# A change to a kernel

A Trainium2 kernel in Tile for eight cores. Each change is traced through the code before it is run; then its result is given, and at the end why.

## The inputs

From the reference program:

~~~python
kernel_name = 'mk_xattn_ffn_d1_seqx_r8_02c0a2'
~~~

The reference program's inputs, by name, type and shape, before any split over the cores:

~~~text
x: bfloat16 [4, 256, 128]
ctx_512: bfloat16 [4, 64, 64]
L0_xattn_Wk: bfloat16 [128, 128]
L0_xattn_bk: bfloat16 [128]
L0_xattn_Wq: bfloat16 [128, 128]
L0_xattn_bq: bfloat16 [128]
L0_xattn_Wv: bfloat16 [128, 128]
L0_xattn_bv: bfloat16 [128]
L0_xattn_Wck: bfloat16 [64, 128]
L0_xattn_bck: bfloat16 [128]
L0_xattn_Wcq: bfloat16 [128, 128]
L0_xattn_bcq: bfloat16 [128]
L0_xattn_Wcv: bfloat16 [64, 128]
L0_xattn_bcv: bfloat16 [128]
L0_xattn_Wp: bfloat16 [128, 128]
L0_xattn_bp: bfloat16 [128]
L0_ffn_Wr: bfloat16 [128, 32]
L0_ffn_br: bfloat16 [32]
L0_ffn_Wg_s: bfloat16 [128, 64]
L0_ffn_bg_s: bfloat16 [64]
L0_ffn_Wu_s: bfloat16 [128, 64]
L0_ffn_bu_s: bfloat16 [64]
L0_ffn_Wd_s: bfloat16 [64, 128]
L0_ffn_bd_s: bfloat16 [128]
L0_ffn_Wg: bfloat16 [32, 128, 64]
L0_ffn_bg: bfloat16 [32, 64]
L0_ffn_Wu: bfloat16 [32, 128, 64]
L0_ffn_bu: bfloat16 [32, 64]
L0_ffn_Wd: bfloat16 [32, 64, 128]
L0_ffn_bd: bfloat16 [32, 128]
~~~

## The kernel

This version passes the check below.

~~~python
import ml_dtypes
import numpy as np
from concourse import bass, mybir
from concourse.libnrt import PhysicalAddress, get_dma_mask_from_physical
from concourse.replica_groups import logical_to_physical_core_id
ACT = mybir.ActivationFunctionType
ALU = mybir.AluOpType
AX = mybir.AxisListType
BF = mybir.dt.bfloat16
F32 = mybir.dt.float32
NE = 8
EPS = 1e-5
P_ = "L0_xattn_"
F_ = "L0_ffn_"
def input_shard_spec():
    batch = ("core_a", "core_b")
    return {"x": (batch, None, None), "ctx_512": (batch, None, None)}
def parity_table():
    t = np.zeros((8, 128, 386), np.float32)
    for r in range(8):
        a = r % 2
        t[r, :, 0:128] = np.eye(128) * (1 - a)
        t[r, :, 128:256] = np.eye(128) * a
        row, q = np.arange(128)[:, None], np.arange(64)[None, :]
        pp, z = 32 * (row // 64) + row % 32, row // 32 % 2
        m = pp <= q - (z > a)
        t[r, :, 256:320] = m
        t[r, :, 320:384] = np.roll(m, 64, axis=0)
        t[r, :, 384 + a] = 1
    return t.astype(ml_dtypes.bfloat16)
def static_table():
    t = np.zeros((128, 260), np.float32)
    t[:, 0:128] = np.eye(128)
    t[:, 132:260] = np.eye(128)[:, np.r_[0:64, 96:128, 64:96]]
    for hh in range(4):
        t[:, 128 + hh] = (np.arange(128) % 32) // 8 == hh
    return t.astype(ml_dtypes.bfloat16)
def kernel(tc, ins, outs):
    nc = tc.nc
    PE, V, A, G, SP = nc.tensor, nc.vector, nc.scalar, nc.gpsimd, nc.sync
    out = outs[0]
    ptab = nc.inline_tensor(parity_table(), name="ptab")
    stab = nc.inline_tensor(static_table(), name="stab")
    X, F = (lambda n: ins[P_ + n]), (lambda n: ins[F_ + n])
    with (
        tc.sbuf_pool(name="w", bufs=1) as wp,
        tc.psum_pool(name="ps", bufs=1) as ps,
        tc.manual_schedule(),
    ):
        def sb(shape, name, dt=BF):
            return wp.tile(shape, dt, name=name)
        def pt(bank, shape, name, dt=F32):
            return ps.tile(shape, dt, name=name, offset=2048 * bank)
        def load(eng, src, shape, name):
            t = sb(shape, name)
            eng.dma_start(out=t[:], in_=src)
            return t
        def mm(o, l, r, start=True, stop=True, **kw):
            return PE.matmul(o, lhsT=l, rhs=r, start=start, stop=stop, **kw)
        def acc(o, l, r, start=False):
            mm(o, l, r, start, True, skip_group_check=True)
        ones = sb([128, 128], "ones")
        V.memset(ones[:], 1.0)
        ctx = sb([128, 128], "ctx")
        V.memset(ctx[:], 0.0)
        wq2 = sb([128, 2, 128], "wq2")
        V.memset(wq2[:], 0.0)
        rows = sb([128, 1312], "rows")
        V.memset(rows[:, 0:512], 0.0)
        V.memset(rows[:, 512:1312], 0.0)
        wc2 = sb([128, 2, 128], "wc2")
        V.memset(wc2[64:128], 0.0)
        wgu = sb([128, 2, 128], "wgu")
        V.memset(wgu[:, :, 64:128], 0.0)
        wds = sb([128, 128], "wds")
        V.memset(wds[64:128], 0.0)
        x_sb = load(SP, ins["x"][0].rearrange("(p a) c -> p a c", a=2), [128, 2, 128], "x_sb")
        A.preload_act_table_set("abs_reciprocal_sqrt_and_small")
        pid = A.partition_id()
        A.dma_start(out=wq2[:, bass.ds(pid % 2, 1), :], in_=X("Wq")[:, :].unsqueeze(1))
        ct = load(A, ptab[bass.ds(pid, 1), :, :].rearrange("o p f -> p (o f)"), [128, 386], "ct")
        SP.dma_start(out=ctx[0:64, 0:64], in_=ins["ctx_512"][0])
        st = load(SP, stab[:, :], [128, 260], "st")
        wk = load(SP, X("Wk")[:, :], [128, 128], "wk")
        SP.dma_start(out=wc2[0:64, 0, :], in_=X("Wck")[:, :])
        wcq = load(SP, X("Wcq")[:, :], [128, 128], "wcq")
        wv = load(SP, X("Wv")[:, :], [128, 128], "wv")
        SP.dma_start(out=wc2[0:64, 1, :], in_=X("Wcv")[:, :])
        R = {}
        off = 0
        for n, k in [(P_ + "bq", 128), (P_ + "bk", 128), (P_ + "bcq", 128), (P_ + "bck", 128),
                     (P_ + "bv", 128), (P_ + "bcv", 128), (P_ + "bp", 128),
                     (F_ + "bg_s", 128), (F_ + "bu_s", 128), (F_ + "bd_s", 128), (F_ + "br", 32)]:
            R[n] = rows[:, off : off + k]
            off += k
        def load_row(n):
            k = ins[n].shape[0]
            G.dma_start(out=R[n][0:1, 0:k], in_=ins[n].rearrange("(o n) -> o n", o=1))
        for n in ("bq", "bk", "bcq", "bck", "bv", "bcv", "bp"):
            load_row(P_ + n)
        for n in ("br", "bg_s", "bu_s", "bd_s"):
            load_row(F_ + n)
        bd4 = sb([128, 128], "bd4")
        G.dma_start(out=bd4[:], in_=F("bd")[:, :].unsqueeze(1).to_broadcast([32, 4, 128]))
        wg = sb([128, 32, 64], "wg")
        wu = sb([128, 32, 64], "wu")
        def load_half(t, n, e):
            SP.dma_start(out=t[:, e : e + 16, :], in_=F(n)[e : e + 16].rearrange("e c i -> c e i"))
        load_half(wg, "Wg", 0)
        bgu = sb([128, 8, 16], "bgu")
        V.memset(bgu[:, 2:8], 0.0)
        for z, n in enumerate(("bg", "bu")):
            SP.dma_start(out=bgu[:, z, :], in_=F(n).rearrange("e i -> (e i)").rearrange("(p k) -> p k", k=16))
        load_half(wg, "Wg", 16)
        wpj = load(SP, X("Wp")[:, :], [128, 128], "wpj")
        wr = load(SP, F("Wr")[:, :], [128, 32], "wr")
        load_half(wu, "Wu", 0)
        SP.dma_start(out=wgu[:, 0, 0:64], in_=F("Wg_s")[:, :])
        SP.dma_start(out=wgu[:, 1, 0:64], in_=F("Wu_s")[:, :])
        SP.dma_start(out=wds[0:64, :], in_=F("Wd_s")[:, :])
        load_half(wu, "Wu", 16)
        wd = load(SP, F("Wd").rearrange("e i c -> (e i) c").rearrange("(p k) c -> p k c", k=16), [128, 16, 128], "wd")
        P = sb([128, 16, 4, 64], "P")
        G.memset(P[:, 8:16, 2, :], 0.0)
        every = sb([128, 8, 128], "every")
        G.memset(every[:], 0.0)
        G.tensor_scalar(bd4[:], bd4[:], 0.25, None, op0=ALU.mult)
        ident = st[:, 0:128]
        hm = st[:, 128:132]
        swap = st[:, 132:260]
        S0, S1 = ct[:, 0:128], ct[:, 128:256]
        mask = ct[:, 256:384].rearrange("p (s q) -> p s q", s=2)
        epst = sb([128, 1], "epst", F32)
        V.memset(epst[:], EPS)
        Pc = sb([128, 16, 64], "Pc")
        va = sb([128, 2, 16, 9], "va")
        vca = sb([128, 8, 2, 9], "vca")
        V.memset(va[:, :, :, 8:9], 1.0)
        V.memset(vca[:], 0.0)
        V.memset(vca[0:64, :, 0, 8:9], 1.0)
        V.memset(vca[64:128, :, 1, 8:9], 1.0)
        st6 = sb([128, 2, 6], "st6", F32)
        mv = sb([128, 2, 2], "mv", F32)
        for a in range(2):
            V.bn_stats(st6[:, a, :], x_sb[:, a, :])
        for a in range(2):
            V.bn_aggr(mv[:, a, :], st6[:, a, :])
        rstd = sb([128, 2], "rstd", F32)
        A.activation(rstd[:], mv[:, :, 1], ACT.Abs_reciprocal_sqrt, bias=epst[:])
        A.preload_act_table_set("exp_and_others")
        xc = sb([128, 2, 128], "xc")
        for a in range(2):
            V.tensor_scalar(xc[:, a, :], x_sb[:, a, :], mv[:, a, 0:1], None, op0=ALU.subtract)
        sume = sb([128, 1], "sume", F32)
        V.memset(sume[:], 2e-9 / 32)
        xn = sb([128, 2, 128], "xn")
        for a in range(2):
            V.tensor_scalar(xn[:, a, :], xc[:, a, :], rstd[:, a : a + 1], None, op0=ALU.mult)
        V.memset(P[:, 0:8, 2, :], 0.0)
        def warm(t, n, k, fresh=False):
            for i in range(n):
                acc(t[:, 512 - k : 512], ones[:], ones[:, 0:1].to_broadcast([128, k]), fresh and i == 0)
        w0 = pt(3, [128, 512], "w0")
        warm(w0, 6, 512, True)
        ctp = pt(5, [128, 128], "ctp", BF)
        PE.transpose(ctp[:], ctx[:], ident)
        ctxT = sb([128, 2, 64], "ctxT")
        A.copy(ctxT[:], ctp[:, 0:64].unsqueeze(1).to_broadcast([128, 2, 64]))
        qp = pt(0, [128, 128], "qp")
        kp = [pt(1, [128, 128], "kp0"), pt(7, [128, 128], "kp1")]
        mm(qp[:], R[P_ + "bq"], ones[:], True, False)
        tp = [pt(3 + z, [128, 4, 32], "tp%d" % z) for z in range(2)]
        xk = sb([128, 2, 2, 2, 32], "xk")
        xq = xk[:].rearrange("p j f z q -> p (j f) z q")
        for z in range(2):
            mm(tp[z][:].rearrange("p a b -> p (a b)"), xn[:, z, :], swap)
        for j in range(2):
            mm(kp[j][:], R[P_ + "bk"], ones[:], True, False)
        for z in range(2):
            V.tensor_copy(xq[:, :, z, :], tp[z][:])
        for z in range(2):
            mm(qp[:], wq2[:, z, :], xq[:, :, z, :], False, z == 1)
        def keys_of(j):
            return xk[:, j].rearrange("p f z q -> p (f z q)")
        for j in range(2):
            mm(kp[j][:], wk[:], keys_of(j), False, True)
        kcp = pt(6, [128, 64], "kcp")
        mm(kcp[:], R[P_ + "bck"], ones[:, 0:64], True, False)
        mm(kcp[:], wc2[:, 0, :], ctxT[:, 0, :], False, True)
        qbd = sb([128, 4, 128], "qbd")
        ownf = sb([128, 2], "ownf", F32)
        V.tensor_copy(ownf[:], ct[:, 384:386])
        qpq = qp[:].rearrange("p (a b) -> p a b", a=4)
        qbq = qbd[:].rearrange("p h (a b) -> p h a b", a=4)
        for c in (slice(1, 3), slice(0, 4, 3)):
            V.tensor_tensor(qbq[:, :, c, :], qpq[:, c, :].unsqueeze(1).to_broadcast([128, 4, 2, 32]),
                            hm.unsqueeze(2).unsqueeze(3).to_broadcast([128, 4, 2, 32]), op=ALU.mult)
        kT = sb([128, 256], "kT")
        A.copy(kT[:, 0:128], kp[0][:])
        A.copy(kT[:, 128:256], kp[1][:])
        wcq2 = sb([128, 2, 128], "wcq2")
        for z in range(2):
            V.tensor_scalar(wcq2[:, z, :], wcq[:], ownf[:, z : z + 1], None, op0=ALU.mult)
        bT = sb([128, 128], "bT")
        scale = float(np.float32(1.0 / np.sqrt(8)))
        E = sb([128, 3, 16, 32], "E")
        def rows_of(g):
            return slice(32 * g, 32 * g + 32)
        def heads(half):
            return slice(8 * half, 8 * half + 8)
        sA = [pt(2, [128, 2, 512], "sA0"), pt(4, [128, 2, 512], "sA1")]
        for j in range(2):
            for g in range(4):
                r = rows_of(g)
                mm(sA[g // 2][:, g % 2, 128 * j : 128 * j + 128].rearrange("p (h q) -> p h q", h=4),
                   kT[r, 128 * j : 128 * j + 128], qbd[r, :, 32 * j + 32 : 32 * j + 64])
        for half in range(2):
            A.activation(E[:, 0:2, heads(half), :].rearrange("p s (g h) q -> p g s (h q)", g=2),
                         sA[half][:, :, 0:256].rearrange("p g (s x) -> p g s x", s=2), ACT.Exp, scale=scale)
        def scores_b(half):
            t = pt((0, 2)[half], [128, 2, 512], "sB%d" % half)
            for j in range(2):
                for g in (2 * half, 2 * half + 1):
                    r = rows_of(g)
                    mm(t[64 * j : 64 * j + 64, g % 2, 256:384].rearrange("p (h q) -> p h q", h=4),
                       kT[r, 192 * j : 192 * j + 64], qbd[r, :, 96 * j : 96 * j + 32])
            for f in range(2):
                for g in (2 * half, 2 * half + 1):
                    r = rows_of(g)
                    mm(t[:, g % 2, 0:256].rearrange("p (h q) -> p h q", h=4)[:, :, 32 * f : 32 * f + 32],
                       kT[r, 0:128], qbd[r, :, 96 - 32 * f : 128 - 32 * f])
            A.activation(E[:, 2, heads(half), :].rearrange("p (g h) q -> p g (h q)", g=2), t[:, :, 256:384], ACT.Exp, scale=scale)
            A.activation(P[:, heads(half), 1, :].rearrange("p (g h) q -> p g h q", g=2),
                         t[:, :, 0:256].rearrange("p g (h q) -> p g h q", h=4), ACT.Exp, scale=scale)
        def scores_c(half):
            t = pt((4, 0)[half], [128, 2, 512], "sC%d" % half)
            if half == 0:
                warm(t[:, 0, :], 4, 256, True)
            for j in range(2):
                for g in (2 * half, 2 * half + 1):
                    r = rows_of(g)
                    mm(t[:, g % 2, 128 * j : 128 * j + 128],
                       kcbd[r, 2 * j : 2 * j + 2, :].rearrange("p a b -> p (a b)"), qcT[r, :])
            A.activation(Pc[:, heads(half), :].rearrange("p (g h) q -> p g (h q)", g=2), t[:, :, 0:256], ACT.Exp, scale=scale)
        def mask_high(half):
            hs = heads(half)
            V.tensor_tensor(P[:, hs, 0:4:3, 32:64], E[:, 0:2, hs, :].rearrange("p s h q -> p h s q"),
                            mask[:, :, 32:64].unsqueeze(1).to_broadcast([128, 8, 2, 32]), op=ALU.mult)
        def mask_low(half):
            hs = heads(half)
            V.tensor_tensor(P[:, hs, 0:4:3, 0:32], E[:, 2, hs, :].unsqueeze(2).to_broadcast([128, 8, 2, 32]),
                            mask[:, :, 0:32].unsqueeze(1).to_broadcast([128, 8, 2, 32]), op=ALU.mult)
        scores_b(0)
        kcbd = sb([128, 4, 64], "kcbd")
        V.tensor_tensor(kcbd[:], kcp[:].unsqueeze(1).to_broadcast([128, 4, 64]),
                        hm.unsqueeze(2).to_broadcast([128, 4, 64]), op=ALU.mult)
        vp = pt(7, [128, 512], "vp")
        for j in range(2):
            v = vp[:, 128 * j : 128 * j + 128]
            acc(v, ones[:], R[P_ + "bv"], j == 0)
            acc(v, keys_of(j), wv[:])
        acc(vp[:, 256:384], ones[:], R[P_ + "bcv"])
        acc(vp[:, 256:384], ctxT[:].rearrange("p a b -> p (a b)"), wc2[:, 1, :])
        qcp = pt(6, [128, 128], "qcp")
        acc(qcp[:], R[P_ + "bcq"], ones[:], True)
        for z in range(2):
            for o, k in ((qcp[:, 0:64], xq[:, 0:2, z, :]), (qcp[:, 64:96], xq[:, 3, z, :]), (qcp[:, 96:128], xq[:, 2, z, :])):
                acc(o, wcq2[:, z, :], k)
        qcT = sb([128, 128], "qcT")
        mask_high(0)
        V.tensor_copy(va[:, :, :, 0:8], vp[:, 0:256].rearrange("p (j h d) -> p j h d", j=2, h=16))
        scores_b(1)
        V.tensor_copy(qcT[:], qcp[:])
        mask_low(0)
        mask_high(1)
        mask_low(1)
        for half in range(2):
            pr = slice(64 * half, 64 * half + 64)
            V.tensor_copy(vca[pr, :, half, 0:8],
                          vp[pr, 256:384].rearrange("p (j two d) -> p j two d", j=8, two=2)[:, :, half, :])
        scores_c(0)
        scores_c(1)
        fin = sb([128, 128], "fin")
        def sums_in_range(rec):
            t1 = sb([128, 32], "t1")
            t2 = sb([128, 32], "t2")
            cnt = sb([128, 1], "cnt", F32)
            junk = sb([128, 32], "junk", F32)
            r = rec[:].rearrange("p a b -> p (a b)")
            V.tensor_scalar(t1[:], r, 1e-30, None, op0=ALU.is_ge)
            V.scalar_tensor_tensor(t2[:], r, 1e25, t1[:], op0=ALU.is_le, op1=ALU.mult)
            cp = pt(6, [128, 32], "cp")
            mm(cp[:], ones[:], t2[:])
            return cp, cnt, junk
        def attend_and_finish(checked):
            ysw = pt(6, [128, 512], "ysw")
            ysf = ysw[:, 0:144].rearrange("p (h d) -> p h d", h=16)
            ycr = pt(5, [128, 16, 9], "ycr")
            x1p = pt(7, [128, 512], "x1p")
            def pv_second(half):
                for h in range(8 * half, 8 * half + 8):
                    acc(ysf[:, h, :], P[:, h, 2:4, :].rearrange("p a b -> p (a b)"), va[:, 1, h, :], h == 0)
            def pv_first(half):
                for h in range(8 * half, 8 * half + 8):
                    acc(ysf[:, h, :], P[:, h, 0:2, :].rearrange("p a b -> p (a b)"), va[:, 0, h, :])
            def pv_cross(half):
                for pr in range(4 * half, 4 * half + 4):
                    acc(ycr[:, 2 * pr : 2 * pr + 2, :].rearrange("p a b -> p (a b)"),
                        Pc[:, 2 * pr : 2 * pr + 2, :].rearrange("p a b -> p (a b)"),
                        vca[:, pr, :, :].rearrange("p a b -> p (a b)"), pr == 0)
            pv_second(0)
            pv_first(0)
            pv_second(1)
            pv_first(1)
            def residual(o):
                acc(o, S0, x_sb[:, 0, :], True)
                acc(o, S1, x_sb[:, 1, :])
                acc(o, ones[:], R[P_ + "bp"])
            residual(x1p[:, 0:128])
            if checked:
                btp = pt(4, [128, 128], "btp")
                mm(btp[:], bgu[:].rearrange("p a b -> p (a b)"), ident)
                A.copy(bT[:], btp[:])
            pv_cross(0)
            pv_cross(1)
            warm(x1p, 2, 256)
            rec = sb([128, 2, 16], "rec", F32)
            yn = sb([128, 2, 16, 8], "yn")
            for z, y in enumerate((ysf, ycr)):
                V.reciprocal(rec[:, z, :], y[:, :, 8])
                V.tensor_tensor(yn[:, z], y[:, :, 0:8], rec[:, z, :].unsqueeze(2).to_broadcast([128, 16, 8]), op=ALU.mult)
            cnt = unsafe = None
            gp, up = {}, {}
            def bias_one(c, z):
                t = pt(((4, 2, 0, 7), (5, 3, 1, 5))[z][c], [128, 512], "gu"[z] + str(c))
                (gp, up)[z][c] = t
                k = 16 * z + 4 * c
                acc(t[:], bT[:], ident[:, k : k + 4].unsqueeze(2).to_broadcast([128, 4, 128]), True)
            def bias(c):
                bias_one(c, 0)
                bias_one(c, 1)
            ytp = [pt(6, [128, 128], "ytp0", BF), pt(3, [128, 128], "ytp1", BF)]
            PE.transpose(ytp[0][:], yn[:, 0].rearrange("p a b -> p (a b)"), ident)
            yT = sb([128, 2, 128], "yT")
            A.copy(yT[:, 0, :], ytp[0][:])
            A.preload_act_table_set("abs_reciprocal_sqrt_and_small")
            bias_one(2, 0)
            warm(x1p, 1, 128)
            PE.transpose(ytp[1][:], yn[:, 1].rearrange("p a b -> p (a b)"), ident)
            bias_one(2, 1)
            if checked:
                cp, cnt, junk = sums_in_range(rec)
            acc(x1p[:, 0:128], yT[:, 0, :], wpj[:])
            V.tensor_copy(yT[:, 1, :], ytp[1][:])
            acc(x1p[:, 0:128], yT[:, 1, :], wpj[:])
            bias(0)
            bias(1)
            s6 = sb([128, 6], "s6", F32)
            mv2 = sb([128, 2], "mv2", F32)
            V.bn_stats(s6[:], x1p[:, 0:128])
            V.bn_aggr(mv2[:], s6[:])
            rs2 = sb([128, 1], "rs2", F32)
            A.activation(rs2[:], mv2[:, 1:2], ACT.Abs_reciprocal_sqrt, bias=epst[:])
            if checked:
                A.activation(junk[:], cp[:], ACT.Copy, accum_out=cnt[:])
            A.preload_act_table_set("silu_and_others")
            xn2 = sb([128, 128], "xn2")
            V.tensor_scalar(xn2[:], x1p[:, 0:128], mv2[:, 0:1], rs2[:], op0=ALU.subtract, op1=ALU.mult)
            xt2 = pt(6, [128, 128], "xt2", BF)
            PE.transpose(xt2[:], xn2[:], ident)
            bias_one(3, 0)
            xT = sb([128, 128], "xT")
            V.tensor_copy(xT[:], xt2[:])
            wgf = wg[:].rearrange("p e i -> p (e i)").rearrange("p (q k) -> p k q", k=16)
            wuf = wu[:].rearrange("p e i -> p (e i)").rearrange("p (q k) -> p k q", k=16)
            sil = sb([128, 16, 128], "sil")
            su = sb([128, 16, 128], "su")
            act = sb([128, 16, 128], "act")
            def fl(z, c):
                return z[:, 4 * c : 4 * c + 4, :].rearrange("p a b -> p (a b)")
            def gate(c):
                for kk in range(4):
                    acc(gp[c][:, 128 * kk : 128 * kk + 128], wgf[:, 4 * c + kk, :], xT[:])
            def upp(c):
                for kk in range(4):
                    acc(up[c][:, 128 * kk : 128 * kk + 128], wuf[:, 4 * c + kk, :], xT[:])
            def silu(c, a=0, b=512):
                A.activation(fl(sil, c)[:, a:b], gp[c][:, a:b], ACT.Silu)
            def su_mul(c, a=0, b=512):
                V.tensor_tensor(fl(su, c)[:, a:b], fl(sil, c)[:, a:b], up[c][:, a:b], op=ALU.mult)
            lgt = pt(6, [128, 32], "lgt")
            lg = lgt[:]
            mm(lg, ones[:], R[F_ + "br"], True, False)
            mm(lg, xT[:], wr[:], False, True)
            top = sb([128, 8], "top", F32)
            V.max(top[:], lg)
            rest = sb([128, 32], "rest", F32)
            V.match_replace(rest[:], top[:], lg, -3.0e38)
            sel = sb([128, 32], "sel", F32)
            V.tensor_scalar(sel[:], rest[:], -1.0e38, None, op0=ALU.is_le)
            def w_mul(c, eng=V, k0=0, k1=4):
                ks = slice(4 * c + k0, 4 * c + k1)
                eng.tensor_tensor(act[:, ks, :], su[:, ks, :], wbc[:].unsqueeze(1).to_broadcast([128, k1 - k0, 128]), op=ALU.mult)
            P2 = G if checked else V
            gate(0)
            silu(0, 0, 256)
            th = sb([128, 32], "th", F32)
            A.activation(th[:], lg, ACT.Tanh, scale=0.5)
            silu(0, 256, 512)
            upp(0)
            su_mul(0, 0, 256)
            wun = sb([128, 32, 4], "wun")
            ssum = sb([128, 1], "ssum", F32)
            V.scalar_tensor_tensor(wun[:], th[:].unsqueeze(2).to_broadcast([128, 32, 4]), 1.0,
                                   sel[:].unsqueeze(2).to_broadcast([128, 32, 4]), op0=ALU.add, op1=ALU.mult)
            su_mul(0, 256, 512)
            gate(1)
            silu(1)
            gate(2)
            silu(2)
            upp(1)
            gate(3)
            wtp = pt(6, [128, 128], "wtp", BF)
            PE.transpose(wtp[:], wun[:].rearrange("p a b -> p (a b)"), ident)
            wbc = sb([128, 128], "wbc")
            A.copy(wbc[:], wtp[:])
            silu(3)
            upp(2)
            w_mul(0, P2)
            su_mul(1)
            w_mul(1, P2, 0, 2)
            bias_one(3, 1)
            upp(3)
            u3 = sb([128, 512], "u3")
            A.copy(u3[:], up[3][:])
            su_mul(2)
            w_mul(1, V, 2, 4)
            w_mul(2)
            shp = pt(6, [128, 256], "shp")
            acc(shp[:, 0:128], R[F_ + "bg_s"], ones[:], True)
            acc(shp[:, 128:256], R[F_ + "bu_s"], ones[:])
            acc(shp[:, 0:128], wgu[:, 0, :], xT[:])
            acc(shp[:, 128:256], wgu[:, 1, :], xT[:])
            ssil = sb([128, 128], "ssil")
            A.activation(ssil[:], shp[:, 0:128], ACT.Silu)
            sjunk = sb([128, 32], "sjunk", F32)
            A.activation(sjunk[:], wun[:, :, 0], ACT.Identity, bias=sume[:], accum_out=ssum[:])
            V.tensor_tensor(fl(su, 3), fl(sil, 3), u3[:], op=ALU.mult)
            if checked:
                unsafe = nc.values_load(
                    cnt[0:1, :].bitcast(mybir.dt.int32),
                    engines=[mybir.EngineType.PE, mybir.EngineType.Activation, mybir.EngineType.DVE],
                    skip_runtime_bounds_check_because="only compared, never an address")
            sact = sb([128, 128], "sact")
            V.tensor_tensor(sact[:], ssil[:], shp[:, 128:256], op=ALU.mult)
            w_mul(3, V, 0, 3)
            w_mul(3, V, 3, 4)
            rinv = sb([128, 1], "rinv", F32)
            V.reciprocal(rinv[:], ssum[:])
            rp = pt(2, [128, 128], "rp")
            acc(rp[:], wbc[:], bd4[:], True)
            def down(c, k0=0, k1=4):
                for k in range(4 * c + k0, 4 * c + k1):
                    acc(rp[:], act[:, k, :], wd[:, k, :])
            shd = pt(3, [128, 128], "shd")
            residual(shd[:])
            for z in range(2):
                acc(shd[:], yT[:, z, :], wpj[:])
            acc(shd[:], ones[:], R[F_ + "bd_s"])
            down(1, 2, 4)
            down(0)
            down(2)
            down(1, 0, 2)
            acc(shd[:], sact[:], wds[:])
            base = sb([128, 128], "base", F32)
            A.copy(base[:], shd[:])
            meet = sb([128, 1], "meet", F32)
            V.tensor_tensor(meet[:], base[:, 127:128], rinv[:], op=ALU.mult)
            down(3)
            V.scalar_tensor_tensor(fin[:], rp[:], rinv[:], base[:], op0=ALU.mult, op1=ALU.add)
            return unsafe
        unsafe = attend_and_finish(True)
        with tc.If(unsafe != 0x45800000):
            mdup = sb([128, 128], "mdup")
            V.tensor_copy(mdup[:, 0:64], mask[:, 0, :])
            V.tensor_copy(mdup[:, 64:96], mask[:, 1, 32:64])
            V.tensor_copy(mdup[:, 96:128], mask[:, 1, 0:32])
            mtp = pt(0, [128, 128], "mtp")
            mm(mtp[:], mdup[:], ident)
            madd = sb([128, 2, 128], "madd", F32)
            BIG = 1e38
            V.memset(madd[0:64, 1, :], -BIG)
            V.memset(madd[64:128, 0, :], 0.0)
            V.tensor_scalar(madd[0:64, 0, :], mtp[0:64], -1.0, BIG, op0=ALU.add, op1=ALU.mult)
            V.tensor_scalar(madd[64:128, 1, :], mtp[64:128], -1.0, BIG, op0=ALU.add, op1=ALU.mult)
            sm = sb([128, 4, 320], "sm", F32)
            mx = sb([128, 2, 4], "mx", F32)
            pb = sb([128, 4, 256], "pb")
            pcb = sb([128, 4, 64], "pcb")
            A.preload_act_table_set("exp_and_others")
            for g in range(4):
                r = rows_of(g)
                sp = pt(0, [128, 4, 256], "sp")
                sc = pt(2, [128, 4, 64], "sc")
                for hh in range(4):
                    mm(sp[:, hh, :], qbd[r, hh, :], kT[r, :])
                mm(sc[:].rearrange("p a b -> p (a b)"), qcT[r, :], kcbd[r].rearrange("p a b -> p (a b)"))
                V.tensor_tensor(sm[:, :, 0:256], sp[:],
                                madd[:].rearrange("p a b -> p (a b)").unsqueeze(1).to_broadcast([128, 4, 256]), op=ALU.add)
                V.reduce_max(mx[:, 0, :], sm[:, :, 0:256], axis=AX.X)
                V.reduce_max(mx[:, 1, :], sc[:], axis=AX.X)
                V.tensor_tensor(sm[:, :, 0:256], sm[:, :, 0:256],
                                mx[:, 0, :].unsqueeze(2).to_broadcast([128, 4, 256]), op=ALU.subtract)
                V.tensor_tensor(sm[:, :, 256:320], sc[:], mx[:, 1, :].unsqueeze(2).to_broadcast([128, 4, 64]), op=ALU.subtract)
                A.activation(pb[:], sm[:, :, 0:256], ACT.Exp, scale=scale)
                A.activation(pcb[:], sm[:, :, 256:320], ACT.Exp, scale=scale)
                tp = pt(3, [128, 4, 2, 128], "tp", BF)
                tcr = pt(4, [128, 4, 64], "tcr", BF)
                for hh in range(4):
                    for j in range(2):
                        PE.transpose(tp[:, hh, j, :], pb[:, hh, 128 * j : 128 * j + 128], ident)
                for j in range(2):
                    PE.transpose(tcr[:, 2 * j : 2 * j + 2, :].rearrange("p a b -> p (a b)"),
                                 pcb[:, 2 * j : 2 * j + 2, :].rearrange("p a b -> p (a b)"), ident)
                hs = slice(4 * g, 4 * g + 4)
                V.tensor_copy(P[:, hs, 0, :], tp[:, :, 0, 0:64])
                for f in range(2):
                    fo, fi = slice(32 * f, 32 * f + 32), slice(96 - 32 * f, 128 - 32 * f)
                    V.tensor_copy(P[:, hs, 1, fo], tp[:, :, 0, fi])
                    V.tensor_copy(P[:, hs, 3, fo], tp[:, :, 1, fi])
                V.tensor_copy(Pc[:, hs, :], tcr[:])
            attend_and_finish(False)
        with tc.collective(replica_groups=[list(range(8))], shared_outs=[every[:]], sems=1) as cc:
            (recv,) = cc.sems
            for arm in tc.SwitchCoreId([mybir.EngineType.Pool]):
                me = arm.logical % 8
                root = logical_to_physical_core_id(arm.logical - me, arm.node_id_4)
                pa = PhysicalAddress.from_phys(root, node_id=arm.node_id_4)
                full = get_dma_mask_from_physical(arm.pa.phys, root)
                bits = [b for b in range(16) if full >> b & 1]
                cc.remote_dma(every[:, me, :], fin[:], remote_sem=recv, pid=pa.pnc, routing_id=pa.rid,
                              dma_engine_mask=sum(1 << b for b in bits[:NE]))
                if me == 0:
                    cc.wait_inc(recv, 8 * NE, acquire=[every[:]])
        SP.dma_start(out=out.rearrange("b (p a) c -> p b (a c)", a=2),
                     in_=every[:].rearrange("p (b a) c -> p b (a c)", a=2))
~~~

## The check

Each version is built for the chip and then run in the instruction-level simulator with its race detector on. The run must end, and the outputs must be finite and agree with the reference within bounds. A version can fail by a data race, a semaphore race, a deadlock, NaN or inf, wrong values, a read of memory that it has not written, or a refusal by the build. The simulator fills memory that was never written with NaN and refuses most reads of bytes that still belong to an earlier tile. Tile gives a tile its slot at its first write; tiles of one tag take their slots in the order in which the code first writes them, while other ready work may be reordered; a deadlock over slots is found when the kernel is built. The race detector takes semaphore waits and drains, with what follows from them, as order. Queue order serves between TensorE's matmuls and transposes, except in the row-tile case below; on another engine it does not order a compute instruction's write after an earlier compute instruction's read, whatever the distance. It also counts as data races, when nothing orders them, two engines on one PSUM bank and 32-partition quadrant, reads included; two matmuls from different row tiles of one tiling mode into one bank and quadrant; and two Pool instructions in which different Q7 cores both read or both write the same 16 partitions, the cores being counted from each operand's start partition. A wait on an engine's compute instruction covers its earlier compute instructions. Most reads of SBUF or PSUM bytes last written under another tensor's name are refused, padding included.

## Change 1, to the kernel above

~~~diff
--- before.py
+++ after.py
@@ -411,11 +411,12 @@
             su_mul(0, 0, 256)
             wun = sb([128, 32, 4], "wun")
             ssum = sb([128, 1], "ssum", F32)
-            V.scalar_tensor_tensor(wun[:], th[:].unsqueeze(2).to_broadcast([128, 32, 4]), 1.0,
+            P2.scalar_tensor_tensor(wun[:], th[:].unsqueeze(2).to_broadcast([128, 32, 4]), 1.0,
                                    sel[:].unsqueeze(2).to_broadcast([128, 32, 4]), op0=ALU.add, op1=ALU.mult)
             su_mul(0, 256, 512)
             gate(1)
-            silu(1)
+            silu(1, 0, 256)
+            silu(1, 256, 512)
             gate(2)
             silu(2)
             upp(1)
@@ -427,7 +428,8 @@
             silu(3)
             upp(2)
             w_mul(0, P2)
-            su_mul(1)
+            su_mul(1, 0, 256)
+            su_mul(1, 256, 512)
             w_mul(1, P2, 0, 2)
             bias_one(3, 1)
             upp(3)
@@ -470,8 +472,8 @@
             down(1, 2, 4)
             down(0)
             down(2)
+            acc(shd[:], sact[:], wds[:])
             down(1, 0, 2)
-            acc(shd[:], sact[:], wds[:])
             base = sb([128, 128], "base", F32)
             A.copy(base[:], shd[:])
             meet = sb([128, 1], "meet", F32)
~~~

### Trace

1. The diff, hunk by hunk.
 - `wun`'s `scalar_tensor_tensor` moves from `V` to `P2`, which is `G` when `checked` and `V` otherwise. It touches SBUF `th`, `sel` and `wun` only.
 - `silu(1)` splits into columns 0:256 and 256:512. It reads `gp[1]` (bank 2) and writes `sil` rows 4..7.
 - `su_mul(1)` splits the same way. It reads `up[1]` (bank 3) and `sil`, and writes `su` rows 4..7.
 - `acc(shd[:], sact[:], wds[:])` moves ahead of `down(1, 0, 2)`. The two write `shd` (bank 3) and `rp` (bank 2).

2. Is `P2` defined by then? `P2 = G if checked else V` stands just before `gate(0)`, so it is bound before the new use.

3. Are the operands legal for Pool's memory? `th = sb([128, 32], "th", F32)`, `sel` is also an SBUF fp32 tile, and `wun` is SBUF bf16 [128, 32, 4]. None lies in PSUM, which the Trainium skill (GPSIMD Engine Reference) forbids to Pool. The logits `lg` are in bank 6, but only `A.activation(th[:], lg, ...)`, `V.max` and `V.match_replace` read them. The memory suspicion closes.

4. Is the instruction itself legal on Pool? The kernel already gives Pool `tensor_scalar` on `bd4` and `tensor_tensor` in `w_mul`. The new opcode has two tensor inputs, an immediate 1.0, and ops add then mult. The Trainium skill does not say whether Pool takes `scalar_tensor_tensor`; its remarks on it concern VectorE's start partitions. All three operands start at partition 0. This remains an open risk of a build refusal, without a printed line that establishes one.

5. Who writes `th` and `sel` first? ScalarE writes all 32 columns of `th`; VectorE writes all 32 of `sel`. Both are traced before the Pool instruction, so Tile records cross-engine dependencies. The output covers 32·4 = 128 elements per partition: (0,0), a middle (16,2), and the last (31,3). The PE transpose and the `sjunk` activation both read it later, and must now wait on Pool. No byte is left unwritten. The arithmetic is still `(th + 1) * sel`, rounded once to bf16.

6. Can Pool's order form a cycle? Its relevant sequence is `every` memset, `bd4` scaling, `wun`, `w_mul(0)`, then half of `w_mul(1)`. `wun` needs `th` and `sel`, neither made from Pool's later work. The chain is `wun` → `wtp` → `wbc` → `w_mul(0)`. ScalarE reaches `A.copy(wbc[:], wtp[:])` after silus 0 to 2, which do not need Pool. PE reaches the transpose after gates 0..3 and upp 0..1, also independent. The chain runs forward.

7. Could two Pool instructions mix cores on the same partitions? Every one here starts at partition 0 and spans 128, so core k stays on 16k..16k+15 throughout. Outputs `wun` and `act` are distinct as well. This closes.

8. In the conditional pass, `attend_and_finish(False)` selects `V`. Does its rewrite of `th`, `sel` or `wun` race the Pool access? Those new tiles take their predecessors' slots; Tile's release depends on all accessors, Pool's included. The conditional puts no new instruction on Pool, which is absent from the `values_load` engine list.

9. Silu split: `fl(sil, c)[:, a:b]` flattens four rows of 128 to 512. Calls cover 0..255 and 256..511, with no gap. `gate(1)` writes all four bank 2 quarters beforehand. PE next writes `gp[2]` in bank 0, not bank 2. Bank 2 is next written as `rp`, a new tile whose first write follows both readers by release. No bank meeting opens.

10. Multiplication split: the two calls read both halves of `up[1]` after `upp(1)` wrote it. The Pool `w_mul(1, P2, 0, 2)` uses rows 4..5, flat 0..255, supplied by the first call; VectorE's rows 6..7 come from the second. `shd` later takes bank 3 after both reads, again by release.

11. Shared-expert move: `sact` is made from `ssil` and `shp` before `w_mul(3, ...)`; `wds` was loaded earlier. `residual(shd[:])` supplies the opening start and all other `shd` terms still precede the copy. `down(1, 0, 2)` then writes bank 2 while ScalarE may read bank 3, different banks. `rp` was opened by `acc(rp[:], wbc[:], bd4[:], True)`, so moving a bank 3 addition clears none of its bits. `meet` still stands before `down(3)`; every down block still runs once.

12. No data, slot or numerical fault was found. The riskiest access is Pool writing `wun`, ordered to PE by Tile's dependency on `PE.transpose(wtp[:], wun[:]...)`. The remaining doubt is step 4's opcode support. The forecast is a pass, with build refusal as the main alternative.

Verdict before the run: it passes the check (chance of passing: 64 in 100).

### Result

The version was refused by the build.

~~~text
ValueError: I-452: Engine Pool is invalid for TensorScalarPtr instruction. Must be DVE. A scalar_tensor_tensor runs only on the Vector engine (DVE), and the compiler refuses the program. Use nc.vector.scalar_tensor_tensor
~~~

## Trying a fix

Step 4 left this open: with `checked` true, `P2` is `G`, so `wun`'s `scalar_tensor_tensor` is the Pool TensorScalarPtr that I-452 refuses. That line needs VectorE, the only engine the message allows. It is the only such call given to `P2` or `G`; the other hunks stay.

~~~diff
--- before.py
+++ after.py
@@ -412,5 +412,5 @@
             wun = sb([128, 32, 4], "wun")
             ssum = sb([128, 1], "ssum", F32)
-            P2.scalar_tensor_tensor(wun[:], th[:].unsqueeze(2).to_broadcast([128, 32, 4]), 1.0,
+            V.scalar_tensor_tensor(wun[:], th[:].unsqueeze(2).to_broadcast([128, 32, 4]), 1.0,
                                    sel[:].unsqueeze(2).to_broadcast([128, 32, 4]), op0=ALU.add, op1=ALU.mult)
             su_mul(0, 256, 512)
~~~

On `V` the opcode is accepted, as in the version that passes, and `wun` keeps its values. The refusal may have hidden a fault in the other hunks. The halves of `silu(1)` and `su_mul(1)` cover columns 0 to 511, and the moved `shd` addition leaves `rp` in bank 2 untouched. No tile or bank is added, so a pass is likely. Chance of passing: 94 in 100.

The patched version passed the check.

The pass confirms that the call builds on `V` and that the split `silu(1)`, the split `su_mul(1)` and the moved `shd` addition pass together; no run tested any of them alone, and the patched version was not run on a chip. The patch cures the refusal and adds no order. It gives up the move of `wun` to Pool, the part of the change at fault. No other printed line needs the same mend.

## Why change 1 failed

The rule that decides the case comes from the message: it ties the opcode to its engine, whatever the shapes, partitions or memory. Before the change the call stood on `V`, the engine that the rule allows, and so do the kernel's other uses of that operation, in `sums_in_range` and for `fin`.

The build refuses this version, so no program exists and nothing reaches a chip.

The trace in hindsight. Step 4 went wrong. It asked the right question, then left it as "an open risk of a build refusal, without a printed line that establishes one", and step 12 forecast a pass anyway. It set `tensor_scalar` and `tensor_tensor` on `G` beside a third, different opcode, though neither line shows the fused form on Pool.

The printed code gave a warning: every `scalar_tensor_tensor` before the change is on `V`, while Pool receives, the closing collective aside, only `memset`, DMA starts, `tensor_scalar` and `tensor_tensor`. The Trainium skill (VectorE: DVE Perf Modes) treats the operation as a VectorE instruction. Together these called for a higher weight on refusal. Whether an engine accepts an opcode is a fixed rule of the build, whatever the schedule.

Step 3 checked only memory and so could not settle legality. The analyses of the silu split (step 9), the `su_mul` split (step 10) and the moved `acc` (step 11) are consistent with the patched version, which keeps all three and passes.

To carry over. When a change moves an instruction to another engine, check that the engine accepts that exact opcode before tracing its order; support for the two simpler operations that compose it does not show that the fused `scalar_tensor_tensor` may run on Pool.
